# Gate phase: edge-feature loads split into column groups and paced by the row gathers

A Trainium2 kernel in raw Bass, reviewed for correctness before it was run.

## The reference

~~~python
import numpy as np
import jax
import jax.numpy as jnp
def _softmax(x, axis=-1):
    return jax.nn.softmax(x, axis=axis)
def _gelu(x):
    return jax.nn.gelu(x, approximate=True)
def _silu(x):
    return jax.nn.silu(x)
def _sigmoid(x):
    return jax.nn.sigmoid(x)
def _layernorm(x, axis=-1, eps=1e-05):
    m = jnp.mean(x, axis=axis, keepdims=True)
    v = jnp.var(x, axis=axis, keepdims=True)
    return (x - m) / jnp.sqrt(v + eps)
def _scatter_add(tgt, idx, src, axis=0):
    return tgt.at[idx].add(src)
def _segment_sum(src, seg, n):
    return jax.ops.segment_sum(src, seg, n)
kernel_name = 'mk_gnn_resnorm_d2_gnn_r8_a71037'
def setup_inputs(seed: int=0):
    np.random.seed(seed)
    _w = jnp.asarray
    def _rec_inputs():
        import jax
        import jax.numpy as jnp
        _gk = jax.random.key(seed)
        x = -0.000202 + 1 * jax.random.normal(jax.random.fold_in(_gk, 1), (12500, 64), jnp.float32)
        src = jax.random.randint(jax.random.fold_in(_gk, 2), (400000,), 0, 12500, jnp.int32)
        dst = jnp.minimum((12500 * jax.random.uniform(jax.random.fold_in(_gk, 3), (400000,)) ** 2.0).astype(jnp.int32), 99999)
        _o = jnp.argsort(dst, stable=True)
        src = src[_o]
        dst = dst[_o]
        edge_attr_64 = -0.000129727 + 1.00004 * jax.random.normal(jax.random.fold_in(_gk, 12), (400000, 64), jnp.float32)
        return (x, src, dst, edge_attr_64)
    x, src, dst, edge_attr_64 = _rec_inputs()
    def _L0_gnn_setup():
        import jax, jax.numpy as jnp
        import numpy as np
        N_NODES = 12500
        def mean_aggregate(x, src, dst, num_nodes):
            msgs = x[src]
            summed = jax.ops.segment_sum(msgs, dst, num_segments=num_nodes)
            deg = jax.ops.segment_sum(jnp.ones((src.shape[0],), x.dtype), dst, num_segments=num_nodes)
            deg = jnp.maximum(deg, 1.0)
            return summed / deg[:, None]
        key = jax.random.key(seed)
        ks = jax.random.split(key, 8)
        F, H, C = (64, 16, 64)
        E = 125000
        x = jax.random.normal(ks[0], (N_NODES, F), dtype=jnp.float32)
        edge_index = jax.random.randint(ks[1], (2, E), 0, N_NODES, dtype=jnp.int64)
        s = 1.0 / np.sqrt(F)
        sh = 1.0 / np.sqrt(H)
        return {'x': x, 'edge_index': edge_index, 'W_lin': jax.random.normal(ks[2], (F, C), jnp.float32) * s, 'b_lin': jnp.zeros((C,), jnp.float32), 'W1_agg': jax.random.normal(ks[3], (C, H), jnp.float32) * s, 'W1_root': jax.random.normal(ks[4], (C, H), jnp.float32) * s, 'b1': jnp.zeros((H,), jnp.float32), 'W2_agg': jax.random.normal(ks[5], (H, C), jnp.float32) * sh, 'W2_root': jax.random.normal(ks[6], (H, C), jnp.float32) * sh, 'b2': jnp.zeros((C,), jnp.float32)}
    _L0_gnn_all = _L0_gnn_setup()
    _L0_gnn_in = {k: v for k, v in _L0_gnn_all.items() if k in ('W_lin', 'b_lin', 'W1_agg', 'W1_root', 'b1', 'W2_agg', 'W2_root', 'b2')}
    del _L0_gnn_all
    def _L1_gnn_setup():
        import jax, jax.numpy as jnp
        import numpy as np
        LOG2 = float(np.log(2.0))
        def ssp(x):
            return jax.nn.softplus(x) - LOG2
        V, E, F, EIN, H = (6250, 100000, 64, 64, 64)
        key = jax.random.key(seed)
        ks = jax.random.split(key, 16)
        def lin(k, out_d, in_d):
            bound = 1.0 / np.sqrt(in_d)
            k1, k2 = jax.random.split(k)
            W = jax.random.uniform(k1, (out_d, in_d), jnp.float32, -bound, bound)
            b = jax.random.uniform(k2, (out_d,), jnp.float32, -bound, bound)
            return (W, b)
        Wn, bn = lin(ks[0], H, F)
        We1, be1 = lin(ks[1], H, EIN)
        We2, be2 = lin(ks[2], H, H)
        Wc, bc = lin(ks[3], F, H)
        Wp, bp = lin(ks[4], F, F)
        return {'node_feats_in': jax.random.normal(ks[5], (V, F), jnp.float32), 'edge_feats': jax.random.normal(ks[6], (E, EIN), jnp.float32), 'src': jax.random.randint(ks[7], (E,), 0, V, jnp.int32), 'dst': jax.random.randint(ks[8], (E,), 0, V, jnp.int32), 'Wn': Wn, 'bn': bn, 'We1': We1, 'be1': be1, 'We2': We2, 'be2': be2, 'Wc': Wc, 'bc': bc, 'Wp': Wp, 'bp': bp}
    _L1_gnn_all = _L1_gnn_setup()
    _L1_gnn_in = {k: v for k, v in _L1_gnn_all.items() if k in ('Wn', 'bn', 'We1', 'be1', 'We2', 'be2', 'Wc', 'bc', 'Wp', 'bp')}
    del _L1_gnn_all
    return {'x': x, 'src': src, 'dst': dst, 'edge_attr_64': edge_attr_64, 'L0_gnn_W_lin': _L0_gnn_in['W_lin'], 'L0_gnn_b_lin': _L0_gnn_in['b_lin'], 'L0_gnn_W1_agg': _L0_gnn_in['W1_agg'], 'L0_gnn_W1_root': _L0_gnn_in['W1_root'], 'L0_gnn_b1': _L0_gnn_in['b1'], 'L0_gnn_W2_agg': _L0_gnn_in['W2_agg'], 'L0_gnn_W2_root': _L0_gnn_in['W2_root'], 'L0_gnn_b2': _L0_gnn_in['b2'], 'L1_gnn_Wn': _L1_gnn_in['Wn'], 'L1_gnn_bn': _L1_gnn_in['bn'], 'L1_gnn_We1': _L1_gnn_in['We1'], 'L1_gnn_be1': _L1_gnn_in['be1'], 'L1_gnn_We2': _L1_gnn_in['We2'], 'L1_gnn_be2': _L1_gnn_in['be2'], 'L1_gnn_Wc': _L1_gnn_in['Wc'], 'L1_gnn_bc': _L1_gnn_in['bc'], 'L1_gnn_Wp': _L1_gnn_in['Wp'], 'L1_gnn_bp': _L1_gnn_in['bp']}
def reference(x, src, dst, edge_attr_64, L0_gnn_W_lin, L0_gnn_b_lin, L0_gnn_W1_agg, L0_gnn_W1_root, L0_gnn_b1, L0_gnn_W2_agg, L0_gnn_W2_root, L0_gnn_b2, L1_gnn_Wn, L1_gnn_bn, L1_gnn_We1, L1_gnn_be1, L1_gnn_We2, L1_gnn_be2, L1_gnn_Wc, L1_gnn_bc, L1_gnn_Wp, L1_gnn_bp):
    import jax
    import jax.numpy as jnp
    def _L0_gnn_ref(x, edge_index, W_lin, b_lin, W1_agg, W1_root, b1, W2_agg, W2_root, b2):
        import jax, jax.numpy as jnp
        import numpy as np
        N_NODES = 12500
        def mean_aggregate(x, src, dst, num_nodes):
            msgs = x[src]
            summed = jax.ops.segment_sum(msgs, dst, num_segments=num_nodes)
            deg = jax.ops.segment_sum(jnp.ones((src.shape[0],), x.dtype), dst, num_segments=num_nodes)
            deg = jnp.maximum(deg, 1.0)
            return summed / deg[:, None]
        src, dst = (edge_index[0], edge_index[1])
        h = x @ W_lin + b_lin
        agg1 = mean_aggregate(h, src, dst, N_NODES)
        h = jnp.tanh(agg1 @ W1_agg + h @ W1_root + b1)
        agg2 = mean_aggregate(h, src, dst, N_NODES)
        out = jnp.tanh(agg2 @ W2_agg + h @ W2_root + b2)
        return out
    def _L1_gnn_ref(node_feats_in, edge_feats, src, dst, Wn, bn, We1, be1, We2, be2, Wc, bc, Wp, bp):
        import jax, jax.numpy as jnp
        import numpy as np
        LOG2 = float(np.log(2.0))
        def ssp(x):
            return jax.nn.softplus(x) - LOG2
        V = node_feats_in.shape[0]
        h = node_feats_in @ Wn.T + bn
        h_src = h[src]
        w = ssp(edge_feats @ We1.T + be1)
        w = ssp(w @ We2.T + be2)
        m = h_src * w
        agg = jax.ops.segment_sum(m, dst, num_segments=V)
        out = ssp(agg @ Wc.T + bc)
        return out @ Wp.T + bp
    edge_index = jnp.stack([src, dst])
    x = _layernorm(x + _L0_gnn_ref(x, edge_index, L0_gnn_W_lin, L0_gnn_b_lin, L0_gnn_W1_agg, L0_gnn_W1_root, L0_gnn_b1, L0_gnn_W2_agg, L0_gnn_W2_root, L0_gnn_b2), axis=-1)
    x = _layernorm(x + _L1_gnn_ref(x, edge_attr_64, src, dst, L1_gnn_Wn, L1_gnn_bn, L1_gnn_We1, L1_gnn_be1, L1_gnn_We2, L1_gnn_be2, L1_gnn_Wc, L1_gnn_bc, L1_gnn_Wp, L1_gnn_bp), axis=-1)
    return x
_drawn_inputs = setup_inputs
def setup_inputs(seed=0):
    import zlib
    import numpy as np
    out = dict(_drawn_inputs(seed))
    spreads = {'L0_gnn_b_lin': (0.0, 0.1), 'L0_gnn_b1': (0.0, 0.1), 'L0_gnn_b2': (0.0, 0.1)}
    factors = {'L1_gnn_be1': 5.555, 'L1_gnn_bc': 2.736}
    for name, (base, spread) in spreads.items():
        noise = np.random.default_rng([zlib.crc32(name.encode()), seed]).standard_normal(out[name].shape)
        drawn = base * np.exp(spread * noise) if base else spread * noise
        out[name] = jnp.asarray(drawn.astype(out[name].dtype))
    for name, factor in factors.items():
        out[name] = (out[name] * factor).astype(out[name].dtype)
    return out
~~~

## The kernel before

This version passed the check below.

Parts that the change does not touch are left out, as marked.

~~~python
import concourse.bass as bass
import concourse.mybir as mybir
from contextlib import ExitStack
F32 = mybir.dt.float32
F32R = mybir.dt.float32r
I32 = mybir.dt.int32
BF16 = mybir.dt.bfloat16
F16 = mybir.dt.float16
ALU = mybir.AluOpType
ACT = mybir.ActivationFunctionType
AX = mybir.AxisListType
P = 128
V = 12500
E = 400000
F = 64
H = 16
LOG2 = 0.6931471805599453
EPS = 1e-5
SLOTS = 25
EB = P * SLOTS
NB = E // EB
PAIRS = (SLOTS + 1) // 2
HALVES = ((0, 13), (13, SLOTS))
GROUPS = ((0, 4), (4, 7), (7, 10), (10, 13))
NG = len(GROUPS)
WIN = 128
NW = -(-V // WIN)
VP = NW * WIN
ACC = V - 1 + WIN
NQ = NW
VN = P * NQ
NPAIR = NQ // 2
XCUT = (0, 8, 24, 40, NPAIR)
ACUT = (0, 24, NPAIR)
BCUT = (0, 30, 60, 90, NQ)
CQ = 7
PCUT = (0, 14, 42, 70, NQ)
NPACK = NQ // CQ
GQ = 8
NGQ = -(-NQ // GQ)
HALF = VN // 2
DQ = 7
ND = NQ // DQ
DN = DQ * F
assert NB * EB == E and VN <= ACC and NPACK * CQ == NQ
ROW0 = 4 * H
HI, MID, ONES, LO = 0, H, 2 * H, 3 * H
SIZE = (3, 3, 3, 2)
SEL = sum(SIZE)
NGR = len(SIZE)
AT = (0, 3, 6, 9)
# ... lines 52 to 54 left out
PR = 125
DIGITS = 3
PICK = HI1 * H
TOP12 = -4096
BIG = 2.0 ** 126
assert PR * HI1 * HI2 == V and PR + DIGITS == P and HI1 <= HI2 ** DIGITS and PICK <= 512
GSEL = 2
GLOW = 7
GHIGH = NQ // GLOW
GHALF = GHIGH // 2
assert GLOW * GHIGH == NQ and GHALF * F <= 512
def gnn_kernel(nc, x, xw, src, src_sel, src_gate, dst_all, edge_t, W_linT, b_lin, W1_agg, W1_root, b1, W2_parts, W2_diag, WnT, bn, We1T, be1,
               We2T, be2, WcT, bc, WpT, bp, out):
    ctx = ExitStack()
    with ctx:
        def sb(name, shape, dt=F32):
            return ctx.enter_context(nc.sbuf_tensor(name, shape, dt))
        def pb(name, shape):
            return ctx.enter_context(nc.psum_tensor(name, shape, F32))
        def sem(name):
            return ctx.enter_context(nc.semaphore(name))
        p1_table = nc.dram_tensor("p1_table", (VN, ROW0), BF16).ap()
        h1_table = nc.dram_tensor("h1_table", (VN, ROW0), BF16).ap()
        p1_full = nc.dram_tensor("p1_full", (VN, H), F32).ap()
        h1_full = nc.dram_tensor("h1_full", (VN, H), F32).ap()
        hn_table = nc.dram_tensor("hn_table", (VN, F), F32).ap()
        x1_table = nc.dram_tensor("x1_table", (VN, F), F32).ap()
        gate_dram = nc.dram_tensor("gate_dram", (NB, GSEL * P), F16).ap()
        sel_dram = nc.dram_tensor("sel_dram", (NB, (1 + DIGITS) * SEL * P), F16).ap()
# ... lines 84 to 149 left out
        FULL_CUT = (0, halfway[0] // (HI2 * H), HI1)
# ... lines 151 to 155 left out
        rest = mid.enter_context(nc.sbuf_tensor("rest", [P, SEL, H], F32))
        picked = mid.enter_context(nc.sbuf_tensor("picked", [P, SEL, H], F32))
        root = mid.enter_context(nc.sbuf_tensor("root", [P, NQ, H], F32))
        h1_deg = mid.enter_context(nc.sbuf_tensor("h1_deg", [P, NQ, H + 1], F32))
        deg = mid.enter_context(nc.sbuf_tensor("deg", [P, NQ], F32))
        split_sb = mid.enter_context(nc.sbuf_tensor("split_sb", [P, 2, HI1 * HI2, H], F32R))
# ... lines 162 to 198 left out
        FIRST = 5
        ALL_IN = 16 * (len(loads) - FIRST + len(corners))
        def table_tiles(tiles, tag, most):
            tab = tiles.enter_context(nc.sbuf_tensor(f"{tag}_tab", [P, NQ, ROW0], BF16))
            low = tiles.enter_context(nc.sbuf_tensor(f"{tag}_low", [P, most, H], F32))
# ... lines 204 to 215 left out
        SB = SEL * P
# ... lines 217 to 221 left out
        base_diag = tiles.enter_context(nc.sbuf_tensor("base_diag", [NB, 2, NB], F32))
        win_row = tiles.enter_context(nc.sbuf_tensor("win_row", [1, 2, NB], F32))
        dst_ext = tiles.enter_context(nc.sbuf_tensor("dst_ext", [P, 4, NB], F32))
        sel_row = tiles.enter_context(nc.sbuf_tensor("sel_row", [NB, 1 + DIGITS, SB], F16))
        gate_row = tiles.enter_context(nc.sbuf_tensor("gate_row", [NB, GSEL * P], F16))
# ... lines 227 to 229 left out
        digit_i = tiles.enter_context(nc.sbuf_tensor("digit_i", [P, DIGITS, HI2, 32], I32))
        ends = tiles.enter_context(nc.sbuf_tensor("ends", [P, 4], F32))
        most = tiles.enter_context(nc.sbuf_tensor("most", [P, 1], F32))
        most_1 = tiles.enter_context(nc.sbuf_tensor("most_1", [1, 1], F32))
        below = tiles.enter_context(nc.sbuf_tensor("below", [P, 1], F32))
        away = tiles.enter_context(nc.sbuf_tensor("away", [P, HI2, 32], F32))
# ... lines 236 to 238 left out
        p1_n = tiles.enter_context(nc.sbuf_tensor("p1_n", [P, NQ, H], F32))
        x_pair = tiles.enter_context(nc.sbuf_tensor("x_pair", [P, NPAIR * P], F32))
# ... lines 241 to 512 left out
        def pick_phase(tag, table, full, buf, hots, tiles):
            bufs = len(buf)
            took = SLOTS - SEL
            low_hot = [tiles.enter_context(nc.sbuf_tensor(f"{tag}_low_hot{gr}", [P, HI2, SIZE[gr] * P], F32R))
                       for gr in range(NGR)]
            key_off = tiles.enter_context(nc.sbuf_tensor(f"{tag}_key_off", [P, HI2, max(SIZE) * P], F16))
            key_in = [tiles.enter_context(nc.sbuf_tensor(f"{tag}_key_in{u}", [P, SEL * P], F16)) for u in range(2)]
            idx_in = [sem(f"{tag}_idx_in{u}") for u in range(bufs)]
            gathered = [sem(f"{tag}_gathered{u}") for u in range(bufs)]
            block_used = sem(f"{tag}_block_used")
            hot_made = [sem(f"{tag}_hot_made{h}") for h in range(2)]
# ... lines 524 to 535 left out
            dst_pair = tiles.enter_context(nc.sbuf_tensor(f"{tag}_dst_pair", [P, SLOTS, 2], BF16))
# ... lines 537 to 541 left out
            with nc.Block() as block:
                @block.sync
                def _(sp):
# ... lines 545 to 549 left out
                    def body(n, g, u):
# ... lines 551 to 553 left out
                        if inside(n + bufs):
                            sp.wait_ge(gathered[u], 16 * took * (g + 1))
                            sp.dma_start(src_i[u][:, :], src_v[n + bufs]).then_inc(idx_in[u], 16)
                    for u in range(bufs):
# ... lines 558 to 571 left out
                def _(pool):
                    def body(n, g, u):
                        pool.wait_ge(block_used, n + 1)
                        pool.wait_ge(idx_in[u], 16 * (g + 1))
                        pool.sem_inc(waited, 1)
                        for j in range(took):
                            pool.indirect_dma_start(
                                buf[u][:, j, 0:ROW0], None, table,
                                bass.IndirectOffsetOnAxis(ap=src_i[u][:, j:j + 1], axis=0),
                            ).then_inc(gathered[u], 16)
                    with pool.Fori(0, turns) as g:
                        for u in range(bufs):
# ... lines 584 to 587 left out
                def _(act):
                    def low_hots(gr, n, turn, u):
                        es = slice(AT[gr] * P, (AT[gr] + SIZE[gr]) * P)
                        off = key_off[:, :, 0:SIZE[gr] * P]
                        if gr == 0:
                            act.wait_ge(keys_in[u], 32 * turn)
                        act.sem_inc(waited, 1)
                        act.drain()
# ... lines 596 to 613 left out
                def _(pe):
# ... lines 615 to 625 left out
                                    last = pe.matmul(o, low_hot[gr][:, h, e],
                                                     split_sb[:, part, h * HI1:(h + 1) * HI1, :],
                                                     start=(h == 0 and part == 0), stop=(h == HI2 - 1 and part == 1))
                        last.then_inc(pick_psum, 1)
                    def add_up(h, n, g, u):
                        a, b = HALVES[h]
                        since, to, _ = windows(pe, n, h, False)
                        if h == 0:
                            pe.wait_ge(gathered[u], 16 * took * (g + 1))
                        else:
                            pe.wait_ge(msgs_made, n + 1)
                        pe.sem_inc(waited, 1)
                        with pe.Fori(since, to) as visit:
                            pe.wait_ge(acc_added[h], visit + 1)
                            pe.wait_ge(hot_made[h], visit + 1)
                            for j in range(a, b):
                                c = (j % 2) * ROW0
                                last = pe.matmul(sums[h][c:c + ROW0, :], buf[u][:, j, :], hots[h][:, j - a, :],
                                                 start=(j < a + 2), stop=(j >= b - 2))
                            last.then_inc(hot_used[h], 1)
                    def body(n, g, u):
                        if inside(n + 1):
                            pick(0, n + 1)
                        add_up(0, n, g, u)
                        if inside(n + 1):
                            pick(1, n + 1)
                        add_up(1, n, g, u)
                        if inside(n + 1):
                            pick(2, n + 1)
                            pick(3, n + 1)
                    pe.wait_ge(split_made, 4)
                    for gr in range(NGR):
                        pick(gr, 0)
                    with pe.Fori(0, turns) as g:
                        for u in range(bufs):
                            body(bufs * g + u, g, u)
                    for n in range(bufs * turns, NB):
                        body(n, n // bufs, n % bufs)
                @block.vector
                def _(dve):
                    def split_table():
                        tops, rests = [split_sb[0:PR, part].rearrange("p (h a) f -> p a h f", h=HI2) for part in range(2)]
                        dve.wait_ge(split_in, 32)
                        scratch = h1_deg[0:PR, :, :].rearrange("p n c -> p (n c)")
                        for h in range(2):
                            at = slice(FULL_CUT[h], FULL_CUT[h + 1])
                            top = scratch[:, HI2 * H * FULL_CUT[h]:HI2 * H * FULL_CUT[h + 1]].rearrange(
                                "p (a h f) -> p a h f", h=HI2, f=H)
                            dve.tensor_single_scalar(top.bitcast(I32), full_in[h].bitcast(I32), TOP12, ALU.bitwise_and)
                            dve.drain()
                            dve.tensor_copy(tops[:, at], top).then_inc(split_made, 1)
                            dve.tensor_tensor(rests[:, at], full_in[h], top, ALU.subtract).then_inc(split_made, 1)
                    def take(gr, n):
                        dve.wait_ge(pick_psum, NGR * n + gr + 1)
                        found = banks[:, BANK0[gr] * 512:(BANK0[gr] + SIZE[gr]) * 512].rearrange(
                            "p (s c) -> p s c", c=512)[:, :, 0:PICK].rearrange("p s (a f) -> p s f a", f=H)
                        dve.tensor_reduce(picked[:, AT[gr]:AT[gr] + SIZE[gr], :], found, AX.X,
                                          ALU.max).then_inc(pick_taken, 1)
                    def parts(u):
                        o = buf[u][:, SLOTS - SEL:, :]
                        dve.drain()
                        dve.tensor_copy(o[:, :, HI:HI + H], picked[:, :, :])
                        dve.drain()
                        dve.tensor_tensor(rest[:, :, :], picked[:, :, :], o[:, :, HI:HI + H], ALU.subtract)
                        dve.drain()
                        dve.tensor_copy(o[:, :, MID:MID + H], rest[:, :, :])
                        dve.drain()
                        dve.tensor_tensor(o[:, :, LO:LO + H], rest[:, :, :], o[:, :, MID:MID + H],
                                          ALU.subtract).then_inc(msgs_made, 1)
                    def make_hot(h, n, window, used):
                        dve.wait_ge(hot_used[h], used)
                        a, b = HALVES[h]
                        d = dst_f[:, bass.ds(n, 1), a:b].rearrange("p o j -> p (o j)")
                        dve.tensor_scalar(dst_pair[:, a:b, :], d.unsqueeze(2).to_broadcast([P, b - a, 2]),
                                          win_base[:, bass.ds(window, 1)], None, ALU.subtract)
                        dve.drain()
                        dve.tensor_tensor(
                            hots[h].rearrange("p j (w t) -> p j w t", t=2),
                            dst_pair[:, a:b, :].unsqueeze(2).to_broadcast([P, b - a, WIN // 2, 2]),
                            iota_pairs.unsqueeze(1).to_broadcast([P, b - a, WIN // 2, 2]),
                            ALU.is_equal).then_inc(hot_made[h], 1)
                    def half(h, n, since, to, first):
                        with dve.Fori(since, to) as visit:
                            window = nc.s_assert_within(
                                visit - since, 0, NW - 1,
                                skip_runtime_bounds_check_because="a half's dst span NW windows at most")
                            start = nc.s_assert_within(
                                first + window * WIN, 0, V - 1,
                                skip_runtime_bounds_check_because="a visit starts at or before a dst")
                            make_hot(h, n, window, visit + 1)
                            dve.wait_ge(hot_used[h], visit + 2)
                            a_w = acc[:, bass.ds(start, WIN)]
                            dve.tensor_tensor(a_w, a_w, sums[h], ALU.add).then_inc(acc_added[h], 1)
                    def body(n, g, u):
                        since, to, first = windows(dve, n, 0, True)
                        take(3, n)
                        parts(u)
                        half(0, n, since, to, first)
                        if inside(n + 1):
                            take(0, n + 1)
                        since, to, first = windows(dve, n, 1, True)
                        half(1, n, since, to, first)
                        dve.sem_inc(block_used, 1)
                        if inside(n + 1):
                            take(1, n + 1)
                            take(2, n + 1)
                    dve.tensor_copy(iota_ps, iota_half[:, :].bitcast(F32))
                    dve.sem_inc(acc_added[0], 1)
                    dve.sem_inc(acc_added[1], 1)
                    for u in range(bufs):
                        dve.memset(buf[u][:, SLOTS - SEL:, ONES:LO], 1.0)
                    dve.sem_inc(pick_taken, 2)
                    split_table()
                    for gr in range(3):
                        take(gr, 0)
                    with dve.Fori(0, turns) as g:
                        for u in range(bufs):
                            body(bufs * g + u, g, u)
                    for n in range(bufs * turns, NB):
                        body(n, n // bufs, n % bufs)
        def gate_phase(tag, table, buf, hots, tiles):
            bufs = len(buf)
            XE = PAIRS * P
            wide = tiles.enter_context(nc.sbuf_tensor(f"{tag}_wide", [P, 5, XE], F32))
            xT_e = [wide[:, u, :] for u in range(2)]
            lg1, gate_e, lg2 = (wide[:, k, :] for k in range(2, 5))
            s1 = lg1
            idx_in = [sem(f"{tag}_idx_in{u}") for u in range(bufs)]
            gathered = [sem(f"{tag}_gathered{u}") for u in range(bufs)]
            block_used = sem(f"{tag}_block_used")
            hot_made = [sem(f"{tag}_hot_made{h}") for h in range(2)]
            hot_used = [sem(f"{tag}_hot_used{h}") for h in range(2)]
            acc_added = [sem(f"{tag}_acc_added{h}") for h in range(2)]
            sums = [bank[7][:, h * WIN:(h + 1) * WIN] for h in range(2)]
            iota_ps = bank[6][:, 0:WIN]
            took = SLOTS - GSEL
            key_in = [tiles.enter_context(nc.sbuf_tensor(f"{tag}_key_in{u}", [P, GSEL * P], F16)) for u in range(2)]
            low_hot = [tiles.enter_context(nc.sbuf_tensor(f"{tag}_low_hot{s}", [P, GLOW, P], F32R)) for s in range(GSEL)]
            high = tiles.enter_context(nc.sbuf_tensor(f"{tag}_high", [P, GSEL, GHIGH], F32))
            masked = tiles.enter_context(nc.sbuf_tensor(f"{tag}_masked", [P, F, GHIGH], F32))
            keys_in = [sem(f"{tag}_keys_in{u}") for u in range(2)]
            low_made = sem(f"{tag}_low_made")
            pick_psum = sem(f"{tag}_pick_psum")
            pick_taken = sem(f"{tag}_pick_taken")
            e_in = [sem(f"{tag}_e_in{u}") for u in range(2)]
            z1_psum = sem(f"{tag}_z1_psum")
            log1_made = sem(f"{tag}_log1_made")
            s1_made = sem(f"{tag}_s1_made")
            z2_psum = sem(f"{tag}_z2_psum")
            u_made = sem(f"{tag}_u_made")
            log2_made = sem(f"{tag}_log2_made")
            gated = sem(f"{tag}_gated")
            pZ = bank[2:6]
            def turn_of(g, u):
                return bufs // 2 * g + u // 2 + 1
            def cols_of(q):
                a, b = GROUPS[q]
                return slice(a * P, b * P), (b - a) * P
            turns = (NB - 3) // bufs
            def blocks(eng, body):
                with eng.Fori(0, turns) as g:
                    for u in range(bufs):
                        body(bufs * g + u, g, u)
                for n in range(bufs * turns, NB):
                    body(n, n // bufs, n % bufs)
            with nc.Block() as block:
                @block.sync
                def _(sp):
                    def edges_ahead(n, u):
                        sp.wait_ge(z1_psum, NG * n + NG)
                        sp.dma_start(xT_e[u % 2], edge_t[n + 2]).then_inc(e_in[u % 2], 16)
                    def keys(n, u):
                        sp.dma_start(key_in[u][:, :], gate_dram[bass.ds(n, 1), :].to_broadcast([P, GSEL * P])
                                     ).then_inc(keys_in[u], 16)
                    def keys_ahead(n, u):
                        sp.wait_ge(low_made, GSEL * n + GSEL)
                        keys(n + 2, u)
                    def indices_ahead(n, g, u):
                        sp.wait_ge(gathered[u], 16 * took * (g + 1))
                        sp.dma_start(src_i[u][:, :], src_v[n + bufs]).then_inc(idx_in[u], 16)
                    for u in range(bufs):
                        sp.dma_start(src_i[u][:, :], src_v[u]).then_inc(idx_in[u], 16)
                    for u in range(2):
                        sp.dma_start(xT_e[u], edge_t[u]).then_inc(e_in[u], 16)
                        keys(u, u)
                    with sp.Fori(0, turns - 1) as g:
                        for u in range(bufs):
                            edges_ahead(bufs * g + u, u)
                            keys_ahead(bufs * g + u, u)
                            indices_ahead(bufs * g + u, g, u)
                    for n in range(bufs * (turns - 1), NB):
                        if n + 2 < NB:
                            edges_ahead(n, n % bufs)
                            keys_ahead(n, n % bufs)
                        if n + bufs < NB:
                            indices_ahead(n, n // bufs, n % bufs)
                @block.gpsimd
                def _(pool):
                    def body(n, g, u):
                        pool.wait_ge(block_used, n + 1)
                        pool.wait_ge(idx_in[u], 16 * (g + 1))
                        pool.sem_inc(waited, 1)
                        for j in range(took):
                            pool.indirect_dma_start(
                                buf[u][:, j, 0:F], None, table,
                                bass.IndirectOffsetOnAxis(ap=src_i[u][:, j:j + 1], axis=0),
                            ).then_inc(gathered[u], 16)
                    blocks(pool, body)
                @block.tensor
                def _(pe):
                    pe.sem_inc(block_used, bufs)
                    pe.sem_inc(hot_used[0], 1)
                    pe.sem_inc(hot_used[1], 1)
                    def first_layer(n, turn, u):
                        pe.wait_ge(e_in[u], 16 * turn)
                        for q in range(NG):
                            cs, w = cols_of(q)
                            pe.wait_ge(u_made, NG * n + q + 1)
                            pe.matmul(pZ[q][:, 0:w], we1_2[:, :], xT_e[u][:, cs], start=True,
                                      stop=True).then_inc(z1_psum, 1)
                    def second_layer(n):
                        for q, (a, b) in enumerate(GROUPS):
                            pe.wait_ge(s1_made, NG * n + q + 1)
                            for k in range(a, b):
                                last = pe.matmul(pZ[q][:, (k - a) * P:(k - a + 1) * P], s1[:, k * P:(k + 1) * P],
                                                 we2_2[:, :], start=True, stop=True)
                            last.then_inc(z2_psum, 1)
                    def pick(n, s):
                        pe.wait_ge(low_made, GSEL * n + s + 1)
                        pe.wait_ge(pick_taken, GSEL * n + s + 1)
                        for h in range(GLOW):
                            for part in range(2):
                                for c in range(2):
                                    last = pe.matmul(bank[c][:, 0:GHALF * F], low_hot[s][:, h, :],
                                                     hn_split[:, part, h * GHIGH + c * GHALF:h * GHIGH + (c + 1) * GHALF, :],
                                                     start=(h == 0 and part == 0), stop=(h == GLOW - 1 and part == 1))
                        last.then_inc(pick_psum, 1)
                    def add_up(h, n, u):
                        a, b = HALVES[h]
                        since, to, _ = windows(pe, n, h, False)
                        if h == 0:
                            pe.wait_ge(gated, n + 1)
                        pe.sem_inc(waited, 1)
                        with pe.Fori(since, to) as visit:
                            pe.wait_ge(acc_added[h], visit + 1)
                            pe.wait_ge(hot_made[h], visit + 1)
                            for j in range(a, b):
                                c = (j % 2) * F
                                last = pe.matmul(sums[h][c:c + F, :], buf[u][:, j, 0:F], hots[h][:, j - a, :],
                                                 start=(j < a + 2), stop=(j >= b - 2))
                            last.then_inc(hot_used[h], 1)
                        if h == 1:
                            pe.drain().then_inc(block_used, 1)
                    def body(n, g, u):
                        pick(n + 1, 0)
                        second_layer(n + 1)
                        pick(n + 1, 1)
                        add_up(0, n, u)
                        if not isinstance(n, int) or n + 2 < NB:
                            first_layer(n + 2, turn_of(g, u) + 1, u % 2)
                        add_up(1, n, u)
                    first_layer(0, 1, 0)
                    second_layer(0)
                    pick(0, 0)
                    first_layer(1, 1, 1)
                    pick(0, 1)
                    with pe.Fori(0, turns) as g:
                        for u in range(bufs):
                            body(bufs * g + u, g, u)
                    for n in range(bufs * turns, NB - 1):
                        body(n, n // bufs, n % bufs)
                    add_up(0, NB - 1, (NB - 1) % bufs)
                    add_up(1, NB - 1, (NB - 1) % bufs)
                @block.scalar
                def _(act):
                    act.preload_act_table_set("natural_log_exp_and_others")
                    def log_of(o, in_, bias, made):
                        if bias is None:
                            act.activation(o, in_, ACT.Abs)
                        else:
                            act.activation(o, in_, ACT.Abs, bias=bias)
                        act.drain()
                        act.activation(o, o, ACT.Exp, scale=-1.0)
                        act.drain()
                        act.activation(o, o, ACT.Ln, bias=1.0).then_inc(made, 1)
                    def first_logs(n):
                        for q in range(NG):
                            cs, w = cols_of(q)
                            act.wait_ge(z1_psum, NG * n + q + 1)
                            log_of(lg1[:, cs], pZ[q][:, 0:w], c_be1[:, :], log1_made)
                    def second_logs(n):
                        for q in range(NG):
                            cs, w = cols_of(q)
                            act.wait_ge(u_made, NG * n + q + NG + 1)
                            log_of(lg2[:, cs], gate_e[:, cs], None, log2_made)
                    def low_hots(n, s, turn, u):
                        hot = low_hot[s][:, :, :]
                        if s == 0:
                            act.wait_ge(keys_in[u], 16 * turn)
                            act.sem_inc(waited, 1)
                        if not isinstance(n, int) or n > 0:
                            act.wait_ge(pick_psum, GSEL * n + s + 1 - GSEL)
                        for h in range(GLOW):
                            act.activation(hot[:, h, :], key_in[u][:, s * P:(s + 1) * P], ACT.Abs,
                                           bias=node_off[:, h:h + 1])
                        act.drain()
                        act.activation(hot, hot, ACT.Relu, bias=1.0, scale=-1.0).then_inc(low_made, 1)
                    def body(n, g, u):
                        more = not isinstance(n, int) or n + 2 < NB
                        if more:
                            low_hots(n + 2, 0, turn_of(g, u) + 1, u % 2)
                        second_logs(n + 1)
                        if more:
                            first_logs(n + 2)
                            low_hots(n + 2, 1, turn_of(g, u) + 1, u % 2)
                    first_logs(0)
                    low_hots(0, 0, 1, 0)
                    second_logs(0)
                    low_hots(0, 1, 1, 0)
                    first_logs(1)
                    low_hots(1, 0, 1, 1)
                    low_hots(1, 1, 1, 1)
                    with act.Fori(0, turns) as g:
                        for u in range(bufs):
                            body(bufs * g + u, g, u)
                    for n in range(bufs * turns, NB - 1):
                        body(n, n // bufs, n % bufs)
                @block.vector
                def _(dve):
                    dve.tensor_copy(iota_ps, iota_row[:, :])
                    dve.drain()
                    dve.sem_inc(acc_added[0], 1)
                    dve.sem_inc(acc_added[1], 1)
                    dve.sem_inc(u_made, NG)
                    dve.sem_inc(pick_taken, 1)
                    def first_activation(n):
                        for q in range(NG):
                            cs, w = cols_of(q)
                            dve.wait_ge(log1_made, NG * n + q + 1)
                            dve.scalar_tensor_tensor(s1[:, cs], pZ[q][:, 0:w], n_be1[:, :], lg1[:, cs],
                                                     ALU.max, ALU.add).then_inc(s1_made, 1)
                    def second_values(n):
                        for q in range(NG):
                            cs, w = cols_of(q)
                            dve.wait_ge(z2_psum, NG * n + q + 1)
                            dve.tensor_tensor(gate_e[:, cs], pZ[q][:, 0:w], be2_wide[:, 0:w],
                                              ALU.add).then_inc(u_made, 1)
                    def gates(n):
                        for q in range(NG):
                            cs, w = cols_of(q)
                            dve.wait_ge(log2_made, NG * n + q + 1)
                            dve.scalar_tensor_tensor(gate_e[:, cs], gate_e[:, cs], 0.0, lg2[:, cs],
                                                     ALU.max, ALU.add)
                    def take(n, s, u):
                        if s == 0:
                            dve.tensor_tensor(high[:, :, :],
                                              gate_hi[:, bass.ds(n, 1), :].rearrange("p o j -> p (o j)").unsqueeze(2)
                                              .to_broadcast([P, GSEL, GHIGH]),
                                              iota_row[:, 0:GHIGH].unsqueeze(1).to_broadcast([P, GSEL, GHIGH]),
                                              ALU.is_equal)
                        found = banks[:, 0:1024].rearrange("p (c w) -> p c w", w=512)[:, :, 0:GHALF * F].rearrange(
                            "p c (a f) -> p f c a", f=F)
                        mine = high[:, s, :].rearrange("p (c a) -> p c a", c=2).unsqueeze(1).to_broadcast(
                            [P, F, 2, GHALF])
                        dve.drain()
                        dve.wait_ge(pick_psum, GSEL * n + s + 1)
                        dve.tensor_tensor(masked[:, :, :].rearrange("p f (c a) -> p f c a", c=2), found, mine,
                                          ALU.mult).then_inc(pick_taken, 1)
                        dve.drain()
                        dve.tensor_reduce(buf[u][:, took + s, :], masked[:, :, :], AX.X, ALU.add)
                    def make_hot(h, n, window, used):
                        dve.wait_ge(hot_used[h], used)
# ... lines 998 to 1016 left out
                    def add_up(n, g, u, values_ahead=True):
                        since, to, first = windows(dve, n, 0, True)
                        dve.wait_ge(gathered[u], 16 * took * (g + 1))
                        dve.sem_inc(waited, 1)
                        dve.drain()
# ... lines 1022 to 1065 left out
        mean = tiles.enter_context(nc.sbuf_tensor("mean", [P, BCUT[1], H], F32))
        NBC = len(BCUT) - 1
# ... lines 1068 to 1155 left out
        hn_split = hn_held.enter_context(nc.sbuf_tensor("hn_split", [P, 2, NQ, F], F32R))
# ... lines 1157 to 1161 left out
        def norm_tiles(tag):
            def one(name, shape):
                return tiles.enter_context(nc.sbuf_tensor(f"{tag}_{name}", shape, F32))
# ... lines 1165 to 1167 left out
        tanh_w = [tiles.enter_context(nc.sbuf_tensor(f"tanh{b}", [P, GQ, F], F32)) for b in range(3)]
        tanh_t = [t[:, 0:CQ, :] for t in tanh_w]
        top_i = [t[:, :, :].bitcast(I32) for t in tanh_w[0:2]]
        x1T = [tiles.enter_context(nc.sbuf_tensor(f"x1T{b}", [P, GQ * F], F32)) for b in range(2)]
        hn_o = [tiles.enter_context(nc.sbuf_tensor(f"hn_o{b}", [P, GQ, F], F32)) for b in range(2)]
# ... lines 1173 to 1187 left out
        with nc.Block() as block:
            @block.tensor
            def _(pe):
                for k in range(NPACK):
# ... lines 1192 to 1198 left out
                    last.then_inc(c_psum, 1)
                def turn(g):
                    a, b = group(g)
                    pe.wait_ge(f_x1, g + 1)
# ... lines 1203 to 1217 left out
                for g in range(NGQ + 1):
                    if g < NGQ:
                        turn(g)
                    if g > 0:
                        products(g - 1)
# ... lines 1223 to 1461 left out
_INS = ["x", "xw", "src", "src_sel", "src_gate", "dst_all", "edge_t", "W_linT", "b_lin", "W1_agg", "W1_root", "b1", "W2_parts", "W2_diag",
        "WnT", "bn", "We1T", "be1", "We2T", "be2", "WcT", "bc", "WpT", "bp"]
def kernel(x, src, dst, edge_attr_64, L0_gnn_W_lin, L0_gnn_b_lin, L0_gnn_W1_agg, L0_gnn_W1_root, L0_gnn_b1,
# ... lines 1465 to 1503 left out
    for name, value in zip(_INS, values):
        a = np.ascontiguousarray(value)
        arrays[f"in_{name}"] = a
        args.append(nc.dram_tensor(f"in_{name}", a.shape, mybir.dt.from_np(a.dtype), kind="ExternalInput").ap())
    args.append(nc.dram_tensor("out_dram", (VN, F), F32, kind="ExternalOutput").ap())
# ... lines 1509 to 1512 left out
~~~

## The change

The gate phase loads each block's edge features in one large transfer, which competes with the 23 row gathers of the block in progress. This version splits that load into the four column groups the first layer already uses. Each piece is issued only after a chosen number of the block's gathers (3, 8, 13, 18) has completed, so the edge traffic is spread between the gathers. The first-layer wait on `e_in` is scaled to the four transfers per block.

~~~diff
--- before.py
+++ after.py
@@ -777,8 +777,9 @@
             gated = sem(f"{tag}_gated")
             pZ = bank[2:6]
             def turn_of(g, u):
                 return bufs // 2 * g + u // 2 + 1
+            AFTER = (3, 8, 13, 18)
             def cols_of(q):
                 a, b = GROUPS[q]
                 return slice(a * P, b * P), (b - a) * P
             turns = (NB - 3) // bufs
@@ -790,11 +791,14 @@
                     body(n, n // bufs, n % bufs)
             with nc.Block() as block:
                 @block.sync
                 def _(sp):
-                    def edges_ahead(n, u):
+                    def edges_ahead(n, g, u):
                         sp.wait_ge(z1_psum, NG * n + NG)
-                        sp.dma_start(xT_e[u % 2], edge_t[n + 2]).then_inc(e_in[u % 2], 16)
+                        for q in range(NG):
+                            cs, _ = cols_of(q)
+                            sp.wait_ge(gathered[u], 16 * (took * g + AFTER[q]))
+                            sp.dma_start(xT_e[u % 2][:, cs], edge_t[n + 2][:, cs]).then_inc(e_in[u % 2], 16)
                     def keys(n, u):
                         sp.dma_start(key_in[u][:, :], gate_dram[bass.ds(n, 1), :].to_broadcast([P, GSEL * P])
                                      ).then_inc(keys_in[u], 16)
                     def keys_ahead(n, u):
@@ -805,18 +809,20 @@
                         sp.dma_start(src_i[u][:, :], src_v[n + bufs]).then_inc(idx_in[u], 16)
                     for u in range(bufs):
                         sp.dma_start(src_i[u][:, :], src_v[u]).then_inc(idx_in[u], 16)
                     for u in range(2):
-                        sp.dma_start(xT_e[u], edge_t[u]).then_inc(e_in[u], 16)
+                        for q in range(NG):
+                            cs, _ = cols_of(q)
+                            sp.dma_start(xT_e[u][:, cs], edge_t[u][:, cs]).then_inc(e_in[u], 16)
                         keys(u, u)
                     with sp.Fori(0, turns - 1) as g:
                         for u in range(bufs):
-                            edges_ahead(bufs * g + u, u)
+                            edges_ahead(bufs * g + u, g, u)
                             keys_ahead(bufs * g + u, u)
                             indices_ahead(bufs * g + u, g, u)
                     for n in range(bufs * (turns - 1), NB):
                         if n + 2 < NB:
-                            edges_ahead(n, n % bufs)
+                            edges_ahead(n, n // bufs, n % bufs)
                             keys_ahead(n, n % bufs)
                         if n + bufs < NB:
                             indices_ahead(n, n // bufs, n % bufs)
                 @block.gpsimd
@@ -836,9 +842,9 @@
                     pe.sem_inc(block_used, bufs)
                     pe.sem_inc(hot_used[0], 1)
                     pe.sem_inc(hot_used[1], 1)
                     def first_layer(n, turn, u):
-                        pe.wait_ge(e_in[u], 16 * turn)
+                        pe.wait_ge(e_in[u], 16 * NG * turn)
                         for q in range(NG):
                             cs, w = cols_of(q)
                             pe.wait_ge(u_made, NG * n + q + 1)
                             pe.matmul(pZ[q][:, 0:w], we1_2[:, :], xT_e[u][:, cs], start=True,
~~~

## The check

The check is the build for the chip, then a run in the instruction-level simulator with its race detector on. The run must end, and the outputs must be finite and agree with the reference within bounds. The ways it can end:

A. it passes
B. a data race: two accesses to the same memory (SBUF, PSUM or DRAM) that nothing orders, a PSUM bank conflict among them
C. a semaphore race: a wait that different increments can meet, or an increment or clear that is not ordered with a wait and can change what the wait sees
D. deadlock or hang: instructions wait on each other for ever, whether the build finds the cycle, the simulator stops, or the run times out
E. NaN or inf turns up in an output or on the way
F. wrong values: finite, but they differ from the reference by more than the check allows
G. a read of memory that was never written or still holds another tile's data, or an access out of bounds
H. the build refuses the kernel: no space, an operand or instruction that the hardware rules do not allow, or a check of the builder such as low-precision accumulation
I. the chip stops the program with an error

## The review, before the run

**Edge buffer reuse.** `edges_ahead(n, g, u)` still starts with `sp.wait_ge(z1_psum, NG * n + NG)`. All four first-layer matmuls that read `xT_e[n % 2]` have therefore finished before any piece of block n+2 lands there. The four `cols_of(q)` slices are 0:512, 512:896, 896:1280 and 1280:1664. They are disjoint and cover XE = 13·128 = 1664. Safe.

**`e_in` counts.** Each block makes four increments of 16, and the wait is now `16 * NG * turn`.
- Blocks 0 and 1 wait for 64.
- For block k = n+2, `turn_of(g, u) + 1` equals k//2 + 1, which is the number of loads made so far into that half.
- The wait takes the full total. The next four loads into the same half come after `z1_psum`, which follows that wait, so no later load can fill the count. Safe.

**Deadlock.** Piece q of block n+2 now needs gathers of block n.
- Those gathers need `block_used` for block n−bufs and an index load that SP issued at block n−bufs.
- On PE, `first_layer(n + 2)` already stands behind `add_up(0, n)`, whose `gated` wait needs every gather of block n.
- `keys_ahead(n)` is now held until gather 18 of block n. ACT's `low_hots(n + 2, 0)` is delayed with it, and so is `second_logs(n + 1)`.
- Gather n's own waits name only blocks up to n−bufs, so the chain likely leads to earlier blocks. No cycle was found.
- In the tail, `n // bufs` and `n % bufs` name the right gather semaphore, and Pool gathers every block up to NB−1.

**Shapes and builder.** `edge_t[n + 2][:, cs]` slices an access pattern already indexed by the loop value. `16 * (took * g + AFTER[q])` is linear in `g`, like the waits already present. Contiguous runs are 2048 or 1536 bytes. Numerics are unchanged.

**The new waits on `gathered[u]`.** This is the place that deserves the least trust. Pool issues the gathers in `for j in range(took)`, each with `.then_inc(gathered[u], 16)` and no wait between them. Up to 23 transfers of one block are in flight on a single semaphore.

Every earlier wait on it, in SP's `indices_ahead` and DVE's `add_up`, asks for `16 * took * (g + 1)`. That is the sum of all 23, so only one set of increments can meet it. The next turn's gathers into that buffer are ordered behind those waits through `idx_in` and `block_used`.

The new wait is `sp.wait_ge(gathered[u], 16 * (took * g + AFTER[q]))`. At g = 0, q = 0 it asks for 48 out of an eventual 368. Any three completed gathers give 48, and so do partial increments from many of them. The thresholds 128, 208 and 288 are open in the same way.

The Trainium skill's DMA page says that the 16 engines finish independently and post separate increments, that completion on one issuing engine is not first-in first-out, and that an in-flight neighbour can fill a wait meant for an earlier transfer. Program order on Pool's queue therefore does not decide which increments meet 48.

No data depends on these waits: SP uses them only for pacing, and the gathered rows are still read behind the full count. Output values and memory ordering survive any choice. A detector that checks whether a wait is met by a determined set of increments will still object at the first such wait. The case for passing is a detector that treats transfers from one Pool queue as completing in order.

The surrounding code keeps one semaphore per buffer and waits for whole totals, for example `split_in` at 32, which fits a rule against partial counts.

Chances: A 34%, B 3%, C 55%, D 3%, E 0%, F 1%, G 1%, H 3%, I 0%.

Forecast: C

## The result

The version failed with a semaphore race.

~~~text
SemaphoreRace: SP (I-14454) waits for semaphore $204 e3_gathered0 >= 48, which can be met by Pool (I-10515) (incremented it to 16), Pool (I-10518) (incremented it to 32), Pool (I-10521) (incremented it to 48) and also by Pool (I-10569) (incremented it to 304), Pool (I-10572) (incremented it to 320), Pool (I-10575) (incremented it to 336): on hardware the wait may pass after either.
~~~

## The repair

A later version passed the same check. Against the failing version:

~~~diff
--- before.py
+++ after.py
@@ -772,62 +772,67 @@
             log1_made = sem(f"{tag}_log1_made")
             s1_made = sem(f"{tag}_s1_made")
             z2_psum = sem(f"{tag}_z2_psum")
             u_made = sem(f"{tag}_u_made")
             log2_made = sem(f"{tag}_log2_made")
             gated = sem(f"{tag}_gated")
             pZ = bank[2:6]
             def turn_of(g, u):
                 return bufs // 2 * g + u // 2 + 1
-            AFTER = (3, 8, 13, 18)
             def cols_of(q):
                 a, b = GROUPS[q]
                 return slice(a * P, b * P), (b - a) * P
             turns = (NB - 3) // bufs
             def blocks(eng, body):
                 with eng.Fori(0, turns) as g:
                     for u in range(bufs):
                         body(bufs * g + u, g, u)
                 for n in range(bufs * turns, NB):
                     body(n, n // bufs, n % bufs)
             with nc.Block() as block:
                 @block.sync
                 def _(sp):
-                    def edges_ahead(n, g, u):
+                    def edges_part(n, q, u):
+                        cs, _ = cols_of(q)
+                        sp.dma_start(xT_e[u % 2][:, cs], edge_t[n + 2][:, cs]).then_inc(e_in[u % 2], 16)
+                    def edges_ahead(n, u):
                         sp.wait_ge(z1_psum, NG * n + NG)
-                        for q in range(NG):
-                            cs, _ = cols_of(q)
-                            sp.wait_ge(gathered[u], 16 * (took * g + AFTER[q]))
-                            sp.dma_start(xT_e[u % 2][:, cs], edge_t[n + 2][:, cs]).then_inc(e_in[u % 2], 16)
+                        edges_part(n, 0, u)
+                        sp.wait_ge(pick_psum, GSEL * n + 1)
+                        edges_part(n, 1, u)
+                        sp.wait_ge(z2_psum, NG * n + NG)
+                        edges_part(n, 2, u)
+                        sp.wait_ge(pick_psum, GSEL * n + 2)
+                        edges_part(n, 3, u)
                     def keys(n, u):
                         sp.dma_start(key_in[u][:, :], gate_dram[bass.ds(n, 1), :].to_broadcast([P, GSEL * P])
                                      ).then_inc(keys_in[u], 16)
                     def keys_ahead(n, u):
                         sp.wait_ge(low_made, GSEL * n + GSEL)
                         keys(n + 2, u)
                     def indices_ahead(n, g, u):
                         sp.wait_ge(gathered[u], 16 * took * (g + 1))
                         sp.dma_start(src_i[u][:, :], src_v[n + bufs]).then_inc(idx_in[u], 16)
                     for u in range(bufs):
                         sp.dma_start(src_i[u][:, :], src_v[u]).then_inc(idx_in[u], 16)
                     for u in range(2):
                         for q in range(NG):
                             cs, _ = cols_of(q)
                             sp.dma_start(xT_e[u][:, cs], edge_t[u][:, cs]).then_inc(e_in[u], 16)
                         keys(u, u)
                     with sp.Fori(0, turns - 1) as g:
                         for u in range(bufs):
-                            edges_ahead(bufs * g + u, g, u)
+                            edges_ahead(bufs * g + u, u)
                             keys_ahead(bufs * g + u, u)
                             indices_ahead(bufs * g + u, g, u)
                     for n in range(bufs * (turns - 1), NB):
                         if n + 2 < NB:
-                            edges_ahead(n, n // bufs, n % bufs)
+                            edges_ahead(n, n % bufs)
                             keys_ahead(n, n % bufs)
                         if n + bufs < NB:
                             indices_ahead(n, n // bufs, n % bufs)
                 @block.gpsimd
                 def _(pool):
                     def body(n, g, u):
                         pool.wait_ge(block_used, n + 1)
                         pool.wait_ge(idx_in[u], 16 * (g + 1))
                         pool.sem_inc(waited, 1)
~~~

## Which parts matter

Each of these was run through the same check:

- the repair without its part at lines 781 to 781 (from `AFTER = (3, 8, 13, 18)`) of the failing version: passed the check

## Why

**The fault.** It sits in the new wait inside `edges_ahead`:

`sp.wait_ge(gathered[u], 16 * (took * g + AFTER[q]))`

The increments come from Pool, which issues a block's gathers in `for j in range(took):`, each ending in `.then_inc(gathered[u], 16)`. Nothing waits between them. `took = SLOTS - GSEL` is 25 − 2 = 23, so 23 transfers are in flight on one semaphore, and their total is 23 · 16 = 368.

**The arithmetic of the message.**
- The semaphore is `e3_gathered0`, so u = 0.
- The value 48 is 16 · (23 · 0 + 3), so g = 0 and q = 0. This is the lowest of the new thresholds.
- The first three increments named bring the count to 16, 32 and 48. These are gathers j = 0, 1 and 2 of that block.
- The other three bring it to 304, 320 and 336, that is 19 · 16, 20 · 16 and 21 · 16. These are j = 18, 19 and 20. The instruction numbers agree: gathers lie 3 apart, and 10515 + 18 · 3 = 10569.

All six belong to one block's loop. The values printed are those of the simulated order. The checker's objection is that no line fixes this order: if the later three finish first, they alone make 48. Any three completed gathers would do. The wait therefore does not say which gathers are done.

The older waits on the same semaphore do not have this trouble. `indices_ahead` and `add_up` ask for `16 * took * (g + 1)`, the sum of every gather issued so far into that buffer, and only the full set can reach it.

**What the repair does.** It removes the partial wait and leaves the first piece behind `z1_psum` alone and paces the other three by other semaphores: `pick_psum` at `GSEL * n + 1`, `z2_psum` at `NG * n + NG`, and `pick_psum` at `GSEL * n + 2`. In the printed code PE alone increments these, on matmuls that it issues in order, so each value names one point in PE's program.

All these points lie before `first_layer(n + 2)` in PE's code, the first reader of the new pieces. In `body(n - 1)`, or for n = 0 before the loop, PE runs `pick(n, 0)`, `second_layer(n)` and `pick(n, 1)`. `first_layer(n + 2)` follows in `body(n)`. So SP can issue every piece before PE waits for the four of them.

This cures the fault and does not merely silence the check: the wait that several sets of increments could meet is gone. The pacing itself changes, though. Pieces now follow PE's progress and no longer follow the count of finished gathers.

**What has nothing to do with it.** Deleting `AFTER = (3, 8, 13, 18)` does not matter: the repair that keeps this line passed. Dropping `g` from the signature and calls of `edges_ahead`, and moving the transfer into `edges_part`, look like bookkeeping (not run separately). The split into four transfers on `e_in` and the wait `16 * NG * turn` remain in the passing version, so they are not the fault. That wait takes the full sum.

**Not settled.** The message does not show why the checker names gathers 19 to 21 and not, say, 4 to 6. Only the first failure is printed. The thresholds 128, 208 and 288 are also below 368 and open by the same reasoning, but no run shows them reported. A smaller repair would delete the `gathered` wait and issue all four pieces straight after the `z1_psum` wait (not run). Whether each of the three new waits is worth its place in time is not shown either.

## On a chip

On a chip the wait could pass at an unintended moment: the Trainium skill's page "DMA: Bandwidth & Descriptors" says that the engines of a transfer finish independently and that transfers sharing a semaphore can fill one another's count. By the code this would upset only the pacing of the edge loads, since `xT_e` is rewritten behind `z1_psum` and gathered rows are used behind the full count, so no wrong value is expected. No chip run is shown.

## The review in hindsight

The forecast was right. The step that decided it put a number on the new wait, "it asks for 48 out of an eventual 368", and set this against the older waits that ask for `16 * took * (g + 1)`. It also saw that Pool puts no wait between the 23 gathers. The message names this semaphore and this value, which belongs to this turn.

The review kept 34% for a pass, on a detector that treats transfers from one Pool queue as finishing in order. The message rules that detector out.

One imprecise step: "`keys_ahead(n)` is now held until gather 18 of block n". The wait for 288 needs eighteen gathers' worth of increments, not the gather issued eighteenth, which is the very point the review makes later. It does not affect the review's finding of no cycle.

The support drawn from `split_in` at 32 is thin, because its producers are not printed. The waits on `gathered` itself carried the argument without it.

## What to carry to other kernels

When several transfers in flight add to one semaphore, check that each wait asks for a count that only one set of increments can meet, such as the sum of all that have been issued when no further transfer can add to the semaphore before that wait has passed. A lower threshold can be met by different sets of them, and issuing them in order from one queue does not settle which. This holds even where the wait only paces other traffic and guards no data: the checker refused it here. The repair paces instead by `pick_psum` and `z2_psum`, which one engine raises in program order; they follow that engine's progress and not that of the batch.
